# Rework of the sync-engine program: next-chunk prefetch of the activations and position tables, with separate semaphores

A Trainium2 kernel in raw Bass, reviewed for correctness before it was run.

## The reference

~~~python
import numpy as np
import jax
import jax.numpy as jnp
def _softmax(x, axis=-1):
    return jax.nn.softmax(x, axis=axis)
def _gelu(x):
    return jax.nn.gelu(x, approximate=True)
def _silu(x):
    return jax.nn.silu(x)
def _sigmoid(x):
    return jax.nn.sigmoid(x)
def _layernorm(x, axis=-1, eps=1e-05):
    m = jnp.mean(x, axis=axis, keepdims=True)
    v = jnp.var(x, axis=axis, keepdims=True)
    return (x - m) / jnp.sqrt(v + eps)
def _scatter_add(tgt, idx, src, axis=0):
    return tgt.at[idx].add(src)
def _segment_sum(src, seg, n):
    return jax.ops.segment_sum(src, seg, n)
kernel_name = 'mk_sandwich_d1_jaxref_r4_c8a413'
def setup_inputs(seed: int=0):
    np.random.seed(seed)
    _w = jnp.asarray
    def _L0_attn_setup():
        import jax, jax.numpy as jnp
        import numpy as np
        import math
        B, L, D, H = (2, 256, 256, 16)
        d = D // H
        key = jax.random.key(seed)
        ks = jax.random.split(key, 7)
        s = 1.0 / math.sqrt(D)
        sd = 1.0 / math.sqrt(d)
        return {'X': jax.random.normal(ks[0], (B, L, D), jnp.float32), 'q1_w': jax.random.normal(ks[1], (D, D), jnp.float32) * s, 'k1_w': jax.random.normal(ks[2], (D, D), jnp.float32) * s, 'k2_w': jax.random.normal(ks[3], (D, D), jnp.float32) * s, 'gw_w': jax.random.normal(ks[4], (1, d), jnp.float32) * sd, 'sw_w': jax.random.normal(ks[5], (1, d), jnp.float32) * sd, 'c_proj_w': jax.random.normal(ks[6], (D, D), jnp.float32) * s}
    _L0_attn_in = _L0_attn_setup()
    def _L0_ffn_setup():
        import jax, jax.numpy as jnp
        import numpy as np
        DIM = 256
        DEPTH = 2
        HEADS = 8
        DIM_HEAD = 64
        WINDOW = 128
        INNER = HEADS * DIM_HEAD
        HID = int(DIM * 4 * 2 / 3)
        B, N = (2, 2048)
        QK_SCALE = 8.0
        def shift_token(t):
            t1, t2 = jnp.split(t, 2, axis=-1)
            t2 = jnp.pad(t2, ((0, 0), (1, 0), (0, 0)))[:, :-1]
            return jnp.concatenate([t1, t2], axis=-1)
        def l2norm(t):
            return t / jnp.clip(jnp.linalg.norm(t, axis=-1, keepdims=True), 1e-12)
        def rotate_half(x):
            x1, x2 = jnp.split(x, 2, axis=-1)
            return jnp.concatenate([-x2, x1], axis=-1)
        def rotary_xpos(q, k):
            n = q.shape[-2]
            half_idx = jnp.arange(0, DIM_HEAD, 2, dtype=jnp.float32)
            inv_freq = 1.0 / 10000.0 ** (half_idx / DIM_HEAD)
            t = jnp.arange(n, dtype=jnp.float32)
            freqs = t[:, None] * inv_freq[None, :]
            freqs = jnp.concatenate([freqs, freqs], axis=-1)
            base = (half_idx + 0.4 * DIM_HEAD) / (1.4 * DIM_HEAD)
            power = (t - n // 2) / float(WINDOW // 2)
            scale = base[None, :] ** power[:, None]
            scale = jnp.concatenate([scale, scale], axis=-1)
            cos, sin = (jnp.cos(freqs), jnp.sin(freqs))
            q = q * cos * scale + rotate_half(q) * sin * scale
            k = k * cos / scale + rotate_half(k) * sin / scale
            return (q, k)
        def local_attention(q, k, v):
            b, h, n, d = q.shape
            w = n // WINDOW
            bq = q.reshape(b, h, w, WINDOW, d) * QK_SCALE
            bk = k.reshape(b, h, w, WINDOW, d)
            bv = v.reshape(b, h, w, WINDOW, d)
            def look_around(t):
                p = jnp.pad(t, ((0, 0), (0, 0), (1, 0), (0, 0), (0, 0)))
                return jnp.concatenate([p[:, :, :w], p[:, :, 1:]], axis=3)
            bk, bv = (look_around(bk), look_around(bv))
            bt = jnp.arange(n).reshape(w, WINDOW)
            btp = jnp.pad(bt, ((1, 0), (0, 0)), constant_values=-1)
            btk = jnp.concatenate([btp[:w], btp[1:]], axis=1)
            sim = jnp.einsum('bhwid,bhwjd->bhwij', bq, bk)
            i = bt[:, :, None]
            j = btk[:, None, :]
            mask = (i < j) | (i > j + WINDOW) | (j == -1)
            sim = jnp.where(mask, -jnp.finfo(sim.dtype).max, sim)
            attn = jax.nn.softmax(sim, axis=-1)
            out = jnp.einsum('bhwij,bhwjd->bhwid', attn, bv)
            return out.reshape(b, h, n, d)
        def _layer(x, wqkv, qs, ksc, wo, lg, lb, w1, b1, w2, b2):
            b, n, _ = x.shape
            h = shift_token(x)
            qkv = h @ wqkv
            q, k, v = jnp.split(qkv, 3, axis=-1)
            to_heads = lambda t: t.reshape(b, n, HEADS, DIM_HEAD).transpose(0, 2, 1, 3)
            q, k, v = (to_heads(q), to_heads(k), to_heads(v))
            q = l2norm(q) * qs
            k = l2norm(k) * ksc
            q, k = rotary_xpos(q, k)
            o = local_attention(q, k, v)
            o = o.transpose(0, 2, 1, 3).reshape(b, n, INNER)
            x = x + o @ wo
            h = shift_token(x)
            mu = h.mean(-1, keepdims=True)
            var = h.var(-1, keepdims=True)
            h = (h - mu) / jnp.sqrt(var + 1e-05) * lg + lb
            h = h @ w1 + b1
            a, g = jnp.split(h, 2, axis=-1)
            h = a * jax.nn.gelu(g, approximate=False)
            x = x + h @ w2 + b2
            return x
        key = jax.random.key(seed)
        ks = jax.random.split(key, 6)
        return {'x': jax.random.normal(ks[0], (B, N, DIM), jnp.float32), 'wqkv': jax.random.normal(ks[1], (DEPTH, DIM, 3 * INNER), jnp.float32) * 0.02, 'q_scale': jnp.ones((DEPTH, DIM_HEAD), jnp.float32), 'k_scale': jnp.ones((DEPTH, DIM_HEAD), jnp.float32), 'wo': jax.random.normal(ks[2], (DEPTH, INNER, DIM), jnp.float32) * 0.02, 'ln_g': jnp.ones((DEPTH, DIM), jnp.float32), 'ln_b': jnp.zeros((DEPTH, DIM), jnp.float32), 'w1': jax.random.normal(ks[3], (DEPTH, DIM, 2 * HID), jnp.float32) * 0.02, 'b1': jnp.zeros((DEPTH, 2 * HID), jnp.float32), 'w2': jax.random.normal(ks[4], (DEPTH, HID, DIM), jnp.float32) * 0.02, 'b2': jnp.zeros((DEPTH, DIM), jnp.float32)}
    _L0_ffn_in = _L0_ffn_setup()
    _d = {'L0_attn_X': _L0_attn_in['X'], 'L0_attn_q1_w': _L0_attn_in['q1_w'], 'L0_attn_k1_w': _L0_attn_in['k1_w'], 'L0_attn_k2_w': _L0_attn_in['k2_w'], 'L0_attn_gw_w': _L0_attn_in['gw_w'], 'L0_attn_sw_w': _L0_attn_in['sw_w'], 'L0_attn_c_proj_w': _L0_attn_in['c_proj_w'], 'L0_ffn_wqkv': _L0_ffn_in['wqkv'], 'L0_ffn_q_scale': _L0_ffn_in['q_scale'], 'L0_ffn_k_scale': _L0_ffn_in['k_scale'], 'L0_ffn_wo': _L0_ffn_in['wo'], 'L0_ffn_ln_g': _L0_ffn_in['ln_g'], 'L0_ffn_ln_b': _L0_ffn_in['ln_b'], 'L0_ffn_w1': _L0_ffn_in['w1'], 'L0_ffn_b1': _L0_ffn_in['b1'], 'L0_ffn_w2': _L0_ffn_in['w2'], 'L0_ffn_b2': _L0_ffn_in['b2']}
    _x0 = _d['L0_attn_X']
    _d['L0_attn_X'] = jax.random.normal(jax.random.fold_in(jax.random.key(seed), 1), (4, 1024, 256), dtype=_x0.dtype)
    del _x0
    return _d
def reference(L0_attn_X, L0_attn_q1_w, L0_attn_k1_w, L0_attn_k2_w, L0_attn_gw_w, L0_attn_sw_w, L0_attn_c_proj_w, L0_ffn_wqkv, L0_ffn_q_scale, L0_ffn_k_scale, L0_ffn_wo, L0_ffn_ln_g, L0_ffn_ln_b, L0_ffn_w1, L0_ffn_b1, L0_ffn_w2, L0_ffn_b2):
    def _L0_attn_ref(X, q1_w, k1_w, k2_w, gw_w, sw_w, c_proj_w):
        import jax, jax.numpy as jnp
        import numpy as np
        import math
        B, L, D, H = (2, 256, 256, 16)
        d = D // H
        b, l, dim = X.shape
        Q = (X @ q1_w.T).reshape(b, l, H, d)
        K = (X @ k1_w.T).reshape(b, l, H, d)
        V = X.reshape(b, l, H, d)
        W = K[..., :, None] * V[..., None, :]
        G = jax.nn.sigmoid(X.reshape(b, l, H, d) @ gw_w.T)
        G = jnp.clip(G, 1e-06, None)
        Gc = jnp.exp(jnp.clip(jnp.cumsum(jnp.log(G), axis=1), -30.0, 30.0)) + 1e-06
        Gc = Gc[..., None]
        R = jax.nn.silu(K @ sw_w.T)[..., None]
        Wc = jnp.cumsum(W * R / Gc, axis=1) * Gc
        O1 = jnp.einsum('blhd,blhde->blhe', Q, Wc)
        E = V[:, 1:] - O1[:, :-1]
        sqd = math.sqrt(d)
        Qm = Q[:, :-1] * (-1.0 / sqd)
        Qm = -jnp.where(Qm >= 0, Qm, 0.02 * Qm)
        K2 = X[:, :-1] @ k2_w.T
        K2 = jax.nn.sigmoid(K2 / math.sqrt(dim) * 0.02).reshape(b, l - 1, H, d)
        W2 = jnp.cumsum(K2[..., :, None] * E[..., None, :], axis=1)
        O2 = jnp.einsum('blhd,blhde->blhe', Qm, W2)
        O2 = jnp.concatenate([jnp.zeros_like(O2[:, :1]), O2], axis=1)
        out = (O1.reshape(b, l, dim) + O2.reshape(b, l, dim)) @ c_proj_w.T
        return out
    def _L0_ffn_ref(x, wqkv, q_scale, k_scale, wo, ln_g, ln_b, w1, b1, w2, b2):
        import jax, jax.numpy as jnp
        import numpy as np
        DIM = 256
        DEPTH = 2
        HEADS = 8
        DIM_HEAD = 64
        WINDOW = 128
        INNER = HEADS * DIM_HEAD
        HID = int(DIM * 4 * 2 / 3)
        B, N = (2, 2048)
        QK_SCALE = 8.0
        def shift_token(t):
            t1, t2 = jnp.split(t, 2, axis=-1)
            t2 = jnp.pad(t2, ((0, 0), (1, 0), (0, 0)))[:, :-1]
            return jnp.concatenate([t1, t2], axis=-1)
        def l2norm(t):
            return t / jnp.clip(jnp.linalg.norm(t, axis=-1, keepdims=True), 1e-12)
        def rotate_half(x):
            x1, x2 = jnp.split(x, 2, axis=-1)
            return jnp.concatenate([-x2, x1], axis=-1)
        def rotary_xpos(q, k):
            n = q.shape[-2]
            half_idx = jnp.arange(0, DIM_HEAD, 2, dtype=jnp.float32)
            inv_freq = 1.0 / 10000.0 ** (half_idx / DIM_HEAD)
            t = jnp.arange(n, dtype=jnp.float32)
            freqs = t[:, None] * inv_freq[None, :]
            freqs = jnp.concatenate([freqs, freqs], axis=-1)
            base = (half_idx + 0.4 * DIM_HEAD) / (1.4 * DIM_HEAD)
            power = (t - n // 2) / float(WINDOW // 2)
            scale = base[None, :] ** power[:, None]
            scale = jnp.concatenate([scale, scale], axis=-1)
            cos, sin = (jnp.cos(freqs), jnp.sin(freqs))
            q = q * cos * scale + rotate_half(q) * sin * scale
            k = k * cos / scale + rotate_half(k) * sin / scale
            return (q, k)
        def local_attention(q, k, v):
            b, h, n, d = q.shape
            w = n // WINDOW
            bq = q.reshape(b, h, w, WINDOW, d) * QK_SCALE
            bk = k.reshape(b, h, w, WINDOW, d)
            bv = v.reshape(b, h, w, WINDOW, d)
            def look_around(t):
                p = jnp.pad(t, ((0, 0), (0, 0), (1, 0), (0, 0), (0, 0)))
                return jnp.concatenate([p[:, :, :w], p[:, :, 1:]], axis=3)
            bk, bv = (look_around(bk), look_around(bv))
            bt = jnp.arange(n).reshape(w, WINDOW)
            btp = jnp.pad(bt, ((1, 0), (0, 0)), constant_values=-1)
            btk = jnp.concatenate([btp[:w], btp[1:]], axis=1)
            sim = jnp.einsum('bhwid,bhwjd->bhwij', bq, bk)
            i = bt[:, :, None]
            j = btk[:, None, :]
            mask = (i < j) | (i > j + WINDOW) | (j == -1)
            sim = jnp.where(mask, -jnp.finfo(sim.dtype).max, sim)
            attn = jax.nn.softmax(sim, axis=-1)
            out = jnp.einsum('bhwij,bhwjd->bhwid', attn, bv)
            return out.reshape(b, h, n, d)
        def _layer(x, wqkv, qs, ksc, wo, lg, lb, w1, b1, w2, b2):
            b, n, _ = x.shape
            h = shift_token(x)
            qkv = h @ wqkv
            q, k, v = jnp.split(qkv, 3, axis=-1)
            to_heads = lambda t: t.reshape(b, n, HEADS, DIM_HEAD).transpose(0, 2, 1, 3)
            q, k, v = (to_heads(q), to_heads(k), to_heads(v))
            q = l2norm(q) * qs
            k = l2norm(k) * ksc
            q, k = rotary_xpos(q, k)
            o = local_attention(q, k, v)
            o = o.transpose(0, 2, 1, 3).reshape(b, n, INNER)
            x = x + o @ wo
            h = shift_token(x)
            mu = h.mean(-1, keepdims=True)
            var = h.var(-1, keepdims=True)
            h = (h - mu) / jnp.sqrt(var + 1e-05) * lg + lb
            h = h @ w1 + b1
            a, g = jnp.split(h, 2, axis=-1)
            h = a * jax.nn.gelu(g, approximate=False)
            x = x + h @ w2 + b2
            return x
        for l in range(DEPTH):
            x = _layer(x, wqkv[l], q_scale[l], k_scale[l], wo[l], ln_g[l], ln_b[l], w1[l], b1[l], w2[l], b2[l])
        return x
    x = L0_attn_X
    x = x + _layernorm(_L0_attn_ref(_layernorm(x, axis=-1), L0_attn_q1_w, L0_attn_k1_w, L0_attn_k2_w, L0_attn_gw_w, L0_attn_sw_w, L0_attn_c_proj_w), axis=-1)
    x = x + _layernorm(_L0_ffn_ref(_layernorm(x, axis=-1), L0_ffn_wqkv, L0_ffn_q_scale, L0_ffn_k_scale, L0_ffn_wo, L0_ffn_ln_g, L0_ffn_ln_b, L0_ffn_w1, L0_ffn_b1, L0_ffn_w2, L0_ffn_b2), axis=-1)
    return x
_drawn_inputs = setup_inputs
def setup_inputs(seed=0):
    import zlib
    import numpy as np
    out = dict(_drawn_inputs(seed))
    spreads = {'L0_ffn_q_scale': (1.0, 0.6),
     'L0_ffn_k_scale': (1.0, 0.6),
     'L0_ffn_ln_g': (1.0, 0.6),
     'L0_ffn_ln_b': (0.0, 0.8),
     'L0_ffn_b1': (0.0, 0.8),
     'L0_ffn_b2': (0.0, 0.388)}
    factors = {'L0_attn_k2_w': 173.575, 'L0_ffn_w1': 2.791, 'L0_ffn_w2': 2.769}
    for name, (base, spread) in spreads.items():
        noise = np.random.default_rng([zlib.crc32(name.encode()), seed]).standard_normal(out[name].shape)
        drawn = base * np.exp(spread * noise) if base else spread * noise
        out[name] = jnp.asarray(drawn.astype(out[name].dtype))
    for name, factor in factors.items():
        out[name] = (out[name] * factor).astype(out[name].dtype)
    return out
~~~

## The kernel before

This version passed the check below.

Parts that the change does not touch are left out, as marked.

~~~python
from contextlib import ExitStack
import concourse.bass as bass
from concourse import mybir
F32 = mybir.dt.float32
ALU = mybir.AluOpType
ACT = mybir.ActivationFunctionType
AX = mybir.AxisListType
P = 128
D = 256
KD = D // P
BATCH, SEQ = 4, 1024
CHUNKS = SEQ // P
UNITS = 2
PAIRS = BATCH // UNITS
LH, LD = 16, 16
LPAD = 32
LT = LH * LPAD // P
LPT = LH // LT
DEPTH = 2
AH, AD = 8, 64
INNER = AH * AD
AT = INNER // P
HID = 682
HT = (HID + P - 1) // P
HLAST = HID - (HT - 1) * P
QK_SCALE = 8.0
SLOT_OF = (0, 2, 1, 3)
MASKED = -1e30
EPS = 1e-5
LAYER_PE = ["hT", "qk", "v", "qkT", "sa", "sb", "pa", "pb", "av", "oT", "wo", "xs", "h2T", "w1g", "w1a", "w2"]
LAYER_ACT = ["hT", "xph", "qk", "sq", "v", "qkT", "ea", "eb", "pa", "oT", "xph2", "h2T", "gelu"]
LAYER_DVE = ["ss", "ss_clip", "t2", "rot", "sc8", "ma", "nba", "mb", "nbb", "pb", "rden", "on", "x",
             "st_a", "st_b", "ln_agg", "ln_eps", "hn", "hid", "x2"]
LAYER_POOL = ["tab", "t1", "rnorm", "kn", "ln_rstd", "xb2"]
def layered(names):
    return [f"{n}{l}" for l in range(DEPTH) for n in names]
PE_STEPS = ["xT", "qT", "kT", "tok", "cum", "s1a", "s1b", "o1", "shift", "s2a", "s2b", "o2", "OT", "cproj"] \
    + layered(LAYER_PE)
ACT_STEPS = ["XT_halo", "XT", "QT", "QmT", "KT", "K2T", "K2tok", "egate", "lnG", "eL", "O1p", "OT"] \
    + layered(LAYER_ACT)
DVE_STEPS = ["ln0_stats", "ln0_agg", "ln0_eps", "X", "Qm", "K2T", "Ktok", "rdot", "rsum", "K2tok", "gsum", "e1", "sig",
             "G", "R", "Lmin", "Lclip", "Gc", "rGc", "u", "A1a", "A1b", "O1", "dS1", "S1", "En", "En0",
             "A2a", "A2b", "O", "dS2", "S2", "lnc_stats", "lnc_agg", "lnc_eps", "lnc", "mid_x",
             "lnz_stats", "lnz_agg", "lnz_eps", "z"] + layered(LAYER_DVE) \
    + ["lnf_stats", "lnf_agg", "lnf_eps", "lnf", "out"]
POOL_STEPS = ["ln0_rstd", "gdot", "Vu", "acc", "lnc_rstd", "lnz_rstd"] + layered(LAYER_POOL) + ["lnf_rstd"]
LAYER_STAGES = ["h", "qk", "v", "rot", "qkT", "sa", "sb", "pa", "pb", "av", "oT", "wo", "xs", "h2T",
                "w1g", "w1a", "w2"]
STAGES = [(s, None) for s in ("load", "ln0", "xT", "qT", "kT", "tok", "cum", "s1a", "s1b", "o1", "shift",
                              "s2a", "s2b", "o2", "OT", "cproj")] \
    + [(s, l) for l in range(DEPTH) for s in LAYER_STAGES] + [("out", None)]
ORDER = [(s, l, u) for s, l in STAGES for u in range(UNITS)]
class Done:
    def __init__(self, sems, steps):
        assert len(set(steps)) == len(steps)
        self.sems, self.steps, self.at = sems, steps, {n: i + 1 for i, n in enumerate(steps)}
    def value(self, step, chunk):
        return chunk * len(self.steps) + self.at[step]
def build(nc, x, xpos, q1T, k1T, k2T, gw, sw, cT, wqkv, qs, ks, wo, lg, lb, w1, b1, w2, b2, out):
    with ExitStack() as ctx:
        def sb(name, *shape):
            return ctx.enter_context(nc.sbuf_tensor(name, [P, *shape], F32))
        def sem(name):
            return ctx.enter_context(nc.semaphore(name))
        ident, shift, last, tri, ones = (sb(n, P) for n in ("ident", "shift", "last", "tri", "ones"))
        band = sb("band", 2 * P)
        heads = sb("heads", LPT * LD)
# ... lines 68 to 72 left out
        cw = sb("cw", KD, D)
        wqkv_s = [sb(f"wqkv{l}", KD, 3 * INNER) for l in range(DEPTH)]
        wo_s = [sb(f"wo{l}", AT, D) for l in range(DEPTH)]
        w1_s = [sb(f"w1_{l}", KD, 2 * HID) for l in range(DEPTH)]
        w2_s = [sb(f"w2_{l}", HT, D) for l in range(DEPTH)]
        scales = [sb(f"scales{l}", 4, AD) for l in range(DEPTH)]
        lgc, lbc = ([sb(f"{n}{l}", KD) for l in range(DEPTH)] for n in ("lgc", "lbc"))
# ... lines 80 to 85 left out
        XT = per_unit("XT", KD, P + 1)
# ... lines 87 to 93 left out
        prevK = [[sb(f"prevK{l}_{u}", AT, P) for u in range(UNITS)] for l in range(DEPTH)]
        prevV = [[sb(f"prevV{l}_{u}", INNER) for u in range(UNITS)] for l in range(DEPTH)]
        xph = [[sb(f"xph{l}_{u}", P) for u in range(UNITS)] for l in range(DEPTH)]
        xph2 = [[sb(f"xph2{l}_{u}", P) for u in range(UNITS)] for l in range(DEPTH)]
        st6 = per_unit("st6", 2, 6)
        mv = per_unit("mv", 2)
# ... lines 100 to 104 left out
        logG, lc, gc, rgc, uu = (per_unit(n, LH) for n in ("logG", "lc", "gc", "rgc", "uu"))
        ssq, rnorm = per_unit("ssq", 2 * AH), per_unit("rnorm", 2 * AH)
        sc8, mx, nb, den, rden = (per_unit(n, AH) for n in ("sc8", "mx", "nb", "den", "rden"))
        QT = [m[:, 0:516].rearrange("p (t n) -> p t n", t=LT) for m in mid]
        QmT = [m[:, 516:1032].rearrange("p (t n) -> p t n", t=LT) for m in mid]
        KT = [m[:, 1032:1544].rearrange("p (t n) -> p t n", t=LT) for m in mid]
        K2T = [m[:, 1544:2056].rearrange("p (t n) -> p t n", t=LT) for m in mid]
        qkraw = [m[:, 0:1024] for m in mid]
        qkrot = [m[:, 1024:2048] for m in mid]
        qkT = [m[:, 0:1024].rearrange("p (s t n) -> p s t n", s=2, t=AT) for m in mid]
        on = [m[:, 1024:1536] for m in mid]
        oT = [m[:, 1536:2048].rearrange("p (t n) -> p t n", t=AT) for m in mid]
        slA = [ctx.enter_context(nc.psum_tensor(f"slA{u}", [P, 1024], F32)) for u in range(UNITS)]
        slB = [ctx.enter_context(nc.psum_tensor(f"slB{u}", [P, 1024], F32)) for u in range(UNITS)]
        pe_done = Done([sem(f"pe_done{u}") for u in range(UNITS)], PE_STEPS)
        act_done = Done([sem(f"act_done{u}") for u in range(UNITS)], ACT_STEPS)
        dve_done = Done([sem(f"dve_done{u}") for u in range(UNITS)], DVE_STEPS)
        pool_done = Done([sem(f"pool_done{u}") for u in range(UNITS)], POOL_STEPS)
        x_in = [sem(f"x_in{u}") for u in range(UNITS)]
        kv_kept = [[sem(f"kv_kept{l}_{u}") for u in range(UNITS)] for l in range(DEPTH)]
        stored = [sem(f"stored{u}") for u in range(UNITS)]
        w_first, w_rest, stage_in, padded, made, made2 = (sem(n) for n in (
            "w_first", "w_rest", "stage_in", "padded", "made", "made2"))
        class Prog:
            def __init__(self, eng, done):
                self.eng, self.done, self.n = eng, done, [0] * UNITS
            def start(self, chunk, first):
                self.chunk, self.first, self.n = chunk, first, [0] * UNITS
            def wait(self, done, u, step):
                self.eng.wait_ge(done.sems[u], done.value(step, self.chunk))
            def wait_before(self, done, u, step):
                if not self.first:
                    self.eng.wait_ge(done.sems[u], done.value(step, self.chunk) - len(done.steps))
            def inc(self, u, step):
                assert self.done.steps[self.n[u]] == step, (self.done.steps[self.n[u]], step)
                self.n[u] += 1
                return self.done.sems[u], 1
        def walk(eng, prog, stage):
            with eng.Fori(0, PAIRS) as pair:
                prog.start(pair * CHUNKS, True)
                prog.pair, prog.c = pair, 0
                for s, l, u in ORDER:
                    stage(s, l, u)
                with eng.Fori(1, CHUNKS) as c:
                    prog.start(pair * CHUNKS + c, False)
                    prog.pair, prog.c = pair, c
                    for s, l, u in ORDER:
                        stage(s, l, u)
                for u in range(UNITS):
                    eng.wait_ge(stored[u], pair * (CHUNKS * 16) + CHUNKS * 16)
                    for l in range(DEPTH):
                        eng.wait_ge(kv_kept[l][u], pair * (CHUNKS * 32) + CHUNKS * 32)
        block = ctx.enter_context(nc.Block())
        @block.sync
        def _(sp):
            def load(dst, src, s):
                sp.dma_start(dst, src).then_inc(s, 16)
            for i, w in enumerate((q1T, k1T, k2T)):
                load(big[0][:, 512 * i:512 * i + 512].rearrange("p (k n) -> p k n", k=KD),
                     w.rearrange("(k p) n -> p k n", p=P), stage_in)
            load(gwb[:, :], gw.partition_broadcast(P), w_first)
            load(swb[:, :], sw.partition_broadcast(P), w_first)
            load(cw[:, :, :], cT.rearrange("(k p) n -> p k n", p=P), w_first)
            for l in range(DEPTH):
                load(wqkv_s[l][:, :, :], wqkv[l].rearrange("(k p) n -> p k n", p=P), w_rest)
                load(wo_s[l][:, :, :], wo[l].rearrange("(k p) n -> p k n", p=P), w_rest)
                load(w1_s[l][:, :, :], w1[l].rearrange("(k p) n -> p k n", p=P), w_rest)
                load(w2_s[l][:, 0:HT - 1, :], w2[l, 0:(HT - 1) * P].rearrange("(k p) n -> p k n", p=P), w_rest)
                load(w2_s[l][0:HLAST, HT - 1, :], w2[l, (HT - 1) * P:HID], w_rest)
                for i, s in ((0, qs), (2, ks)):
                    row = s[l].rearrange("(a n) -> a n", a=1)
                    half = AD // 2
                    load(scales[l][:, i, :], row.partition_broadcast(P), w_rest)
                    load(scales[l][:, i + 1, 0:half], row[:, half:AD].partition_broadcast(P), w_rest)
                    load(scales[l][:, i + 1, half:AD], row[:, 0:half].partition_broadcast(P), w_rest)
                load(b2b[l][:, :], b2[l].rearrange("(a n) -> a n", a=1).partition_broadcast(P), w_rest)
                with nc.allow_non_contiguous_dma("bias columns, once"):
                    load(lgc[l][:, :], lg[l].rearrange("(k p) -> p k", p=P), w_rest)
                    load(lbc[l][:, :], lb[l].rearrange("(k p) -> p k", p=P), w_rest)
                    for dst, o in ((b1a, 0), (b1g, HID)):
                        load(dst[l][:, 0:HT - 1], b1[l, o:o + (HT - 1) * P].rearrange("(k p) -> p k", p=P), w_rest)
                        load(dst[l][0:HLAST, HT - 1:HT],
                             b1[l, o + (HT - 1) * P:o + HID].rearrange("(p k) -> p k", k=1), w_rest)
            prog = Prog(sp, None)
            def stage(s, l, u):
                if s == "load":
                    prog.wait_before(dve_done, u, "mid_x")
                    prog.wait_before(pool_done, u, f"tab{DEPTH - 1}")
                    row = (prog.pair * UNITS + u) * SEQ + prog.c * P
                    sp.dma_start(xin[u][:, :], x[bass.ds(row, P), :]).then_inc(x_in[u], 16)
                    sp.dma_start(tab[u][:, :, :].rearrange("p a n -> p (a n)"),
                                 xpos[bass.ds(prog.c * P, P), :]).then_inc(x_in[u], 16)
                if s == "oT":
                    prog.wait(pe_done, u, f"av{l}")
                    sp.dma_start(prevK[l][u][:, :, :], qkT[u][:, 1, :, :]).then_inc(kv_kept[l][u], 16)
                    sp.dma_start(prevV[l][u][:, :], vcur[u][:, :]).then_inc(kv_kept[l][u], 16)
            walk(sp, prog, stage)
        @block.gpsimd
        def _(pool):
            g = nc.gpsimd
            for t, v in ((ident, 0.0), (shift, 0.0), (last, 0.0), (tri, 1.0), (ones, 1.0), (band, 0.0),
                         (row0, 1.0), (zero, 0.0), (mhalf, -0.5), (heads, 1.0)):
                g.memset(t[:, :], v).then_inc(made, 1)
            for t in (*Ktok, *K2tok, q1w, k1w, k2w):
                g.memset(t[:], 0.0).then_inc(made, 1)
            pool.wait_ge(made, 10 + 2 * UNITS + 3)
            def sel(t, pattern, base, mult, op, fill):
                g.affine_select(out=t, in_=t, pattern=pattern, base=base, channel_multiplier=mult,
                                compare_op=op, fill=fill).then_inc(made2, 1)
            sel(ident[:, :], [[-1, P]], 0, 1, ALU.not_equal, 1.0)
            sel(shift[:, :], [[-1, P]], 1, 1, ALU.not_equal, 1.0)
            sel(last[:, :], [[-1, P]], -(P - 1), 1, ALU.not_equal, 1.0)
            sel(tri[:, :], [[1, P]], 0, -1, ALU.is_ge, 0.0)
            sel(band[:, 0:P], [[1, P]], 0, -1, ALU.is_ge, MASKED)
            sel(band[:, P:2 * P], [[-1, P]], 0, 1, ALU.is_ge, MASKED)
            sel(row0[:, :], [[0, 1]], 0, 1, ALU.not_equal, 0.0)
            hv = heads[:, :].rearrange("p (h e) -> p h e", h=LPT)
            sel(hv, [[-LPAD, LPT], [0, LD]], 0, 1, ALU.is_ge, 0.0)
            pool.wait_ge(made2, 8)
            sel(hv, [[LPAD, LPT], [0, LD]], LPAD - 1, -1, ALU.is_ge, 0.0)
            pool.wait_ge(w_first, 16 * 3)
            pool.wait_ge(w_rest, 16 * 2 * 18)
            prog = Prog(pool, pool_done)
            W, WB, I = prog.wait, prog.wait_before, prog.inc
            def rstd_of(u, name):
                W(dve_done, u, name + "_eps")
                g.tensor_tensor(rstd[u][:, :], ve[u][:, :], mhalf[:, 0:1], ALU.pow).then_inc(*I(u, name + "_rstd"))
            def stage(s, l, u):
                if s == "ln0":
                    rstd_of(u, "ln0")
                elif s == "tok":
                    W(dve_done, u, "X")
                    g.tensor_tensor(scr2[u][:, :].rearrange("p (h d) -> p h d", h=LH),
                                    X[u][:, :].rearrange("p (h d) -> p h d", h=LH),
                                    gwb[:, None, :].to_broadcast([P, LH, LD]), ALU.mult).then_inc(*I(u, "gdot"))
                elif s == "cum":
                    W(dve_done, u, "u")
                    g.tensor_tensor(Vu[u][:, :].rearrange("p (h d) -> p h d", h=LH),
                                    X[u][:, :].rearrange("p (h d) -> p h d", h=LH),
                                    uu[u][:, :, None].to_broadcast([P, LH, LD]), ALU.mult).then_inc(*I(u, "Vu"))
                    prev = zero[:, 0:LH] if prog.first else acc[u][:, :]
                    g.tensor_tensor(acc[u][:, :], prev, logG[u][:, :], ALU.add).then_inc(*I(u, "acc"))
                elif s == "cproj":
                    rstd_of(u, "lnc")
                    rstd_of(u, "lnz")
                elif s == "h":
                    pool.wait_ge(x_in[u], (prog.chunk + 1) * 32)
                    g.tensor_tensor(tabl[u][:, :, :], tab[u][:, :, :], scales[l][:, :, :],
                                    ALU.mult).then_inc(*I(u, f"tab{l}"))
                elif s == "rot":
                    W(pool_done, u, f"tab{l}")
                    W(act_done, u, f"qk{l}")
                    g.tensor_tensor(qkrot[u].rearrange("p (s h d) -> p s h d", s=2, h=AH),
                                    qkraw[u].rearrange("p (s h d) -> p s h d", s=2, h=AH),
                                    tabl[u][:, 0:4:2, None, :].to_broadcast([P, 2, AH, AD]),
                                    ALU.mult).then_inc(*I(u, f"t1{l}"))
                    W(dve_done, u, f"ss_clip{l}")
                    g.tensor_tensor(rnorm[u][:, :], ssq[u][:, :], mhalf[:, :], ALU.pow).then_inc(*I(u, f"rnorm{l}"))
                    W(pool_done, u, f"rnorm{l}")
                    W(dve_done, u, f"rot{l}")
                    k = qkrot[u][:, INNER:2 * INNER].rearrange("p (h d) -> p h d", h=AH)
                    g.tensor_tensor(k, k, rnorm[u][:, AH:2 * AH, None].to_broadcast([P, AH, AD]),
                                    ALU.mult).then_inc(*I(u, f"kn{l}"))
                elif s == "xs":
                    W(dve_done, u, f"ln_eps{l}")
# ... lines 270 to 274 left out
                elif s == "out":
                    rstd_of(u, "lnf")
            walk(pool, prog, stage)
        @block.scalar
        def _(act):
            def A(out_, in_, func, **kw):
                return nc.scalar.activation(out_, in_, func, **kw)
            act.wait_ge(stage_in, 48)
            act.wait_ge(made, 10 + 2 * UNITS + 3)
            for i, w in enumerate((q1w, k1w, k2w)):
                A(w[:, :, :, 0:LD], big[0][:, 512 * i:512 * i + 512].rearrange("p (k h d) -> p k h d", k=KD, h=LH),
                  ACT.Copy).then_inc(padded, 1)
            act.wait_ge(padded, 3)
            act.wait_ge(made2, 9)
            act.wait_ge(w_rest, 16 * 2 * 18)
            prog = Prog(act, act_done)
            W, WB, I = prog.wait, prog.wait_before, prog.inc
            def stage(s, l, u):
                if s == "ln0":
                    WB(pe_done, u, "tok")
                    halo = zero[:, 0:KD, None] if prog.first else XT[u][:, :, P:P + 1]
                    A(XT[u][:, :, 0:1], halo, ACT.Copy).then_inc(*I(u, "XT_halo"))
                elif s == "xT":
                    W(pe_done, u, "xT")
                    W(act_done, u, "XT_halo")
                    A(XT[u][:, :, 1:P + 1], slA[u][:, 0:D].rearrange("p (k n) -> p k n", k=KD),
                      ACT.Copy).then_inc(*I(u, "XT"))
                elif s == "qT":
                    W(pe_done, u, "qT")
                    q = slB[u][:, :].rearrange("p (t n) -> p t n", t=LT)[:, :, 0:P + 1]
                    A(QT[u], q, ACT.Copy).then_inc(*I(u, "QT"))
                    A(QmT[u], q, ACT.Copy, scale=-1.0 / LD ** 0.5).then_inc(*I(u, "QmT"))
                elif s == "kT":
                    W(pe_done, u, "kT")
                    A(KT[u], slA[u][:, 0:512].rearrange("p (t n) -> p t n", t=LT), ACT.Copy).then_inc(*I(u, "KT"))
                    A(K2T[u], slA[u][:, 512:1024].rearrange("p (t n) -> p t n", t=LT), ACT.Tanh,
                      scale=0.01 / D ** 0.5).then_inc(*I(u, "K2T"))
                elif s == "tok":
                    W(pe_done, u, "tok")
                    A(K2tok[u][:, :, 0:LD], slB[u][:, 512:512 + D].rearrange("p (h d) -> p h d", h=LH), ACT.Tanh,
                      scale=0.01 / D ** 0.5).then_inc(*I(u, "K2tok"))
                    W(dve_done, u, "gsum")
                    A(ez[u][:, :], zz[u][:, :], ACT.Exp, scale=-1.0).then_inc(*I(u, "egate"))
                elif s == "cum":
                    W(dve_done, u, "G")
                    A(logG[u][:, :], gr[u][:, 0:LH], ACT.Ln).then_inc(*I(u, "lnG"))
                elif s == "s1a":
                    W(dve_done, u, "Lclip")
                    A(gc[u][:, :], lc[u][:, :], ACT.Exp).then_inc(*I(u, "eL"))
                elif s == "shift":
                    W(pe_done, u, "shift")
                    A(O1p[u][:, :], O1[u][:, :], ACT.Copy).then_inc(*I(u, "O1p"))
                elif s == "OT":
# ... lines 328 to 333 left out
                elif s == "qk":
                    W(pe_done, u, f"qk{l}")
                    if l:
                        act.wait_ge(kv_kept[l - 1][u], (prog.chunk + 1) * 32)
                    A(qkraw[u], slA[u][:, :], ACT.Copy).then_inc(*I(u, f"qk{l}"))
                    A(big[u][:, 0:1024], slA[u][:, :], ACT.Square).then_inc(*I(u, f"sq{l}"))
                elif s == "v":
                    W(pe_done, u, f"v{l}")
                    if l:
                        act.wait_ge(kv_kept[l - 1][u], (prog.chunk + 1) * 32)
                    elif not prog.first:
                        act.wait_ge(kv_kept[DEPTH - 1][u], prog.chunk * 32)
                    A(vcur[u][:, :], slB[u][:, 0:INNER], ACT.Copy).then_inc(*I(u, f"v{l}"))
                elif s == "qkT":
                    W(pe_done, u, f"qkT{l}")
                    A(qkT[u].rearrange("p s t n -> p (s t n)"), slA[u][:, :], ACT.Copy).then_inc(*I(u, f"qkT{l}"))
                elif s in ("pa", "pb") or s in ("sa", "sb"):
                    if s in ("sa", "sb"):
# ... lines 352 to 364 left out
                elif s == "oT":
                    W(pe_done, u, f"oT{l}")
                    A(oT[u].rearrange("p t n -> p (t n)"), slB[u][:, 0:INNER], ACT.Copy).then_inc(*I(u, f"oT{l}"))
                elif s == "xs":
                    W(pe_done, u, f"xs{l}")
# ... lines 370 to 383 left out
                elif s == "out":
                    W(dve_done, u, "out")
                    row = (prog.pair * UNITS + u) * SEQ + prog.c * P
                    act.dma_start(out[bass.ds(row, P), :], xo[u][:, :]).then_inc(stored[u], 16)
            walk(act, prog, stage)
        @block.tensor
        def _(pe):
# ... lines 391 to 396 left out
            W, WB, I = prog.wait, prog.wait_before, prog.inc
# ... lines 398 to 421 left out
            def stage(s, l, u):
                A, B = slA[u], slB[u]
                if s == "xT":
                    W(dve_done, u, "X")
                    WB(dve_done, u, f"hid{DEPTH - 1}")
                    for k in range(KD):
                        ins = tr(A[:, k * P:(k + 1) * P], X[u][:, k * P:(k + 1) * P], ident[:, :])
                    ins.then_inc(*I(u, "xT"))
                elif s == "qT":
                    W(act_done, u, "XT")
                    WB(dve_done, u, f"x2{DEPTH - 1}")
                    for t in range(LT):
                        for k in range(KD):
                            ins = mm(B[:, t * 256:t * 256 + P + 1],
                                     q1w[:, k, t * LPT:(t + 1) * LPT, :].rearrange("p h d -> p (h d)"),
                                     XT[u][:, k, :], start=k == 0, stop=k == KD - 1)
                    ins.then_inc(*I(u, "qT"))
                elif s == "kT":
                    for i, (w, c0) in enumerate(((k1w, 1), (k2w, 0))):
                        for t in range(LT):
                            for k in range(KD):
                                ins = mm(A[:, 512 * i + t * P:512 * i + (t + 1) * P],
                                         w[:, k, t * LPT:(t + 1) * LPT, :].rearrange("p h d -> p (h d)"),
                                         XT[u][:, k, c0:c0 + P], start=k == 0, stop=k == KD - 1)
                    ins.then_inc(*I(u, "kT"))
                elif s == "tok":
                    W(dve_done, u, "Qm")
                    for i, (w, c0) in enumerate(((k1w, 1), (k2w, 0))):
                        for k in range(KD):
                            ins = mm(B[:, 512 * i:512 * i + D], XT[u][:, k, c0:c0 + P], w[:, k, :, 0:LD],
                                     start=k == 0, stop=k == KD - 1)
                    ins.then_inc(*I(u, "tok"))
                elif s == "cum":
                    W(act_done, u, "lnG")
                    W(act_done, u, "K2T")
                    ins = mm(A[:, 0:LH], tri[:, :], logG[u][:, :], start=True, stop=prog.first)
                    if not prog.first:
                        WB(pool_done, u, "acc")
                        ins = mm(A[:, 0:LH], ones[:, :], acc[u][:, :], start=False, stop=True)
                    ins.then_inc(*I(u, "cum"))
                elif s == "s1a":
                    W(dve_done, u, "Lmin")
                    scores(u, slA, KT, QT, 1, (0, 1)).then_inc(*I(u, "s1a"))
                elif s == "s1b":
                    W(dve_done, u, "K2tok")
                    scores(u, slB, KT, QT, 1, (2, 3)).then_inc(*I(u, "s1b"))
                elif s == "o1":
                    W(dve_done, u, "A1b")
                    W(pool_done, u, "Vu")
                    read_out(u, slA, QT, 1, S1, Vu, Ktok).then_inc(*I(u, "o1"))
                elif s == "shift":
                    W(dve_done, u, "O1")
                    ins = mm(B[:, 0:D], shift[:, :], O1[u][:, :], start=True, stop=prog.first)
                    if not prog.first:
                        ins = mm(B[:, 0:D], last[:, :], O1p[u][:, :], start=False, stop=True)
                    ins.then_inc(*I(u, "shift"))
                elif s == "s2a":
                    W(dve_done, u, "dS1")
# ... lines 480 to 519 left out
                elif s == "qkT":
                    W(pool_done, u, f"kn{l}")
                    W(act_done, u, f"sq{l}")
                    for i in range(2 * AT):
                        ins = tr(A[:, i * P:(i + 1) * P], qkrot[u][:, i * P:(i + 1) * P], ident[:, :])
                    ins.then_inc(*I(u, f"qkT{l}"))
                elif s in ("sa", "sb"):
                    if s == "sa":
                        W(act_done, u, f"qkT{l}")
                        if not prog.first:
                            pe.wait_ge(kv_kept[l][u], prog.chunk * 32)
                    else:
                        W(act_done, u, f"v{l}")
# ... lines 533 to 554 left out
                elif s == "av":
                    W(act_done, u, f"pa{l}")
                    W(dve_done, u, f"pb{l}")
                    for h in range(AH):
# ... lines 559 to 562 left out
                        ins = mm(o, big[u][:, 256 * h + P:256 * h + 256], vcur[u][:, h * AD:(h + 1) * AD],
                                 start=prog.first, stop=True)
                    ins.then_inc(*I(u, f"av{l}"))
                elif s == "oT":
                    W(dve_done, u, f"on{l}")
                    for t in range(AT):
                        ins = tr(B[:, t * P:(t + 1) * P], on[u][:, t * P:(t + 1) * P], ident[:, :])
                    ins.then_inc(*I(u, f"oT{l}"))
                elif s == "wo":
                    W(act_done, u, f"oT{l}")
# ... lines 573 to 605 left out
        def _(dve):
            v = nc.vector
            dve.wait_ge(made2, 9)
            dve.wait_ge(padded, 3)
            dve.wait_ge(w_first, 16 * 3)
            dve.wait_ge(w_rest, 16 * 2 * 18)
            prog = Prog(dve, dve_done)
            W, WB, I = prog.wait, prog.wait_before, prog.inc
# ... lines 614 to 617 left out
            def ln_stats(u, src, name):
# ... lines 619 to 622 left out
                W(dve_done, u, name + "_agg")
                v.tensor_scalar(ve[u][:, :], mv[u][:, 1:2], EPS, None, ALU.add).then_inc(*I(u, name + "_eps"))
            def ln_apply(u, dst, src, name, step):
                W(dve_done, u, name + "_eps")
                W(pool_done, u, name + "_rstd")
                v.tensor_scalar(dst, src, mv[u][:, 0:1], rstd[u][:, 0:1], ALU.subtract,
                                ALU.mult).then_inc(*I(u, step))
            def masked(u, slot, half, step):
                v.tensor_tensor(big[u][:, 1024 * half:1024 * half + 1024].rearrange("p (h n) -> p h n", h=8),
                                slot[u][:, :].rearrange("p (h n) -> p h n", h=8),
                                tri[:, None, :].to_broadcast([P, 8, P]), ALU.mult).then_inc(*I(u, step))
            def grow_state(u, state, n):
                ds = slA[u][:, 512:768].rearrange("p (t n) -> p t n", t=LT)
                hm = heads[:, None, :].to_broadcast([P, LT, LPT * LD])
                tmp = scr[u][:, :].rearrange("p (t n) -> p t n", t=LT)
                v.tensor_tensor(tmp, ds, hm, ALU.mult).then_inc(*I(u, f"dS{n}"))
                W(dve_done, u, f"dS{n}")
                if prog.first:
                    v.tensor_copy(state[u][:, :, :], tmp).then_inc(*I(u, f"S{n}"))
                else:
                    v.tensor_tensor(state[u][:, :, :], state[u][:, :, :], tmp, ALU.add).then_inc(*I(u, f"S{n}"))
            def stage(s, l, u):
                A, B = slA[u], slB[u]
                if s == "ln0":
                    dve.wait_ge(x_in[u], (prog.chunk + 1) * 32)
                    WB(dve_done, u, "lnf")
                    WB(act_done, u, f"gelu{DEPTH - 1}")
                    ln_stats(u, xin[u][:, :], "ln0")
                    ln_apply(u, X[u][:, :], xin[u][:, :], "ln0", "X")
                elif s == "qT":
                    W(act_done, u, "QmT")
                    q = B[:, :].rearrange("p (t n) -> p t n", t=LT)[:, :, 0:P + 1]
                    v.scalar_tensor_tensor(QmT[u], q, -0.02 / LD ** 0.5, QmT[u], ALU.mult,
                                           ALU.max).then_inc(*I(u, "Qm"))
                elif s == "kT":
                    W(act_done, u, "K2T")
                    k2 = K2T[u]
                    v.tensor_scalar(k2, k2, 0.5, 0.5, ALU.mult, ALU.add).then_inc(*I(u, "K2T"))
                elif s == "tok":
                    W(pe_done, u, "tok")
                    k = heads_of(B[:, 0:D], LH)
                    v.tensor_copy(Ktok[u][:, :, 0:LD], k).then_inc(*I(u, "Ktok"))
                    v.tensor_tensor(heads_of(scr[u][:, :], LH), k, swb[:, None, :].to_broadcast([P, LH, LD]),
                                    ALU.mult).then_inc(*I(u, "rdot"))
                    W(dve_done, u, "rdot")
# ... lines 668 to 671 left out
                    v.tensor_scalar(k2, k2, 0.5, 0.5, ALU.mult, ALU.add).then_inc(*I(u, "K2tok"))
                    W(pool_done, u, "gdot")
                    v.tensor_reduce(zz[u][:, 0:LH], heads_of(scr2[u][:, :], LH), AX.X,
                                    ALU.add).then_inc(*I(u, "gsum"))
                    W(act_done, u, "egate")
                    v.tensor_scalar(ez[u][:, :], ez[u][:, :], 1.0, None, ALU.add).then_inc(*I(u, "e1"))
                    W(dve_done, u, "e1")
                    v.reciprocal(sig[u][:, :], ez[u][:, :]).then_inc(*I(u, "sig"))
                    W(dve_done, u, "sig")
                    v.tensor_scalar(gr[u][:, 0:LH], sig[u][:, 0:LH], 1e-6, None, ALU.max).then_inc(*I(u, "G"))
                    v.tensor_tensor(gr[u][:, LH:2 * LH], zz[u][:, LH:2 * LH], sig[u][:, LH:2 * LH],
                                    ALU.mult).then_inc(*I(u, "R"))
                elif s == "cum":
                    W(pe_done, u, "cum")
                    v.tensor_scalar(lc[u][:, :], A[:, 0:LH], 30.0, None, ALU.min).then_inc(*I(u, "Lmin"))
                    W(dve_done, u, "Lmin")
                    v.tensor_scalar(lc[u][:, :], lc[u][:, :], -30.0, None, ALU.max).then_inc(*I(u, "Lclip"))
                    W(act_done, u, "eL")
                    v.tensor_scalar(gc[u][:, :], gc[u][:, :], 1e-6, None, ALU.add).then_inc(*I(u, "Gc"))
                    W(dve_done, u, "Gc")
                    v.reciprocal(rgc[u][:, :], gc[u][:, :]).then_inc(*I(u, "rGc"))
# ... lines 693 to 700 left out
                elif s == "o1":
                    W(pe_done, u, "o1")
                    v.tensor_tensor(heads_of(O1[u][:, :], LH), heads_of(A[:, 0:D], LH),
                                    gc[u][:, :, None].to_broadcast([P, LH, LD]), ALU.mult).then_inc(*I(u, "O1"))
                    grow_state(u, S1, 1)
                elif s == "shift":
# ... lines 707 to 721 left out
                elif s == "cproj":
# ... lines 723 to 725 left out
                    W(dve_done, u, "lnc")
                    v.tensor_tensor(x1[u][:, :], scr[u][:, :], xin[u][:, :], ALU.add).then_inc(*I(u, "mid_x"))
                    W(dve_done, u, "mid_x")
                    ln_stats(u, x1[u][:, :], "lnz")
                    ln_apply(u, X[u][:, :], x1[u][:, :], "lnz", "z")
                elif s == "rot":
# ... lines 732 to 734 left out
                    W(dve_done, u, f"ss{l}")
                    v.tensor_scalar(ssq[u][:, :], ssq[u][:, :], 1e-24, None, ALU.max).then_inc(*I(u, f"ss_clip{l}"))
                    W(pool_done, u, f"tab{l}")
                    raw = qkraw[u].rearrange("p (s h a d) -> p s h a d", s=2, h=AH, a=2)
# ... lines 739 to 771 left out
                elif s == "av":
# ... lines 773 to 775 left out
                    v.tensor_tensor(heads_of(on[u], AH), heads_of(A[:, 0:INNER], AH),
                                    rden[u][:, :, None].to_broadcast([P, AH, AD]), ALU.mult).then_inc(*I(u, f"on{l}"))
                elif s == "wo":
                    W(pe_done, u, f"wo{l}")
                    W(act_done, u, f"xph{l}")
                    v.tensor_tensor(X[u][:, :], X[u][:, :], A[:, 0:D], ALU.add).then_inc(*I(u, f"x{l}"))
                elif s == "xs":
# ... lines 783 to 789 left out
                    W(dve_done, u, f"ln_agg{l}")
                    v.tensor_scalar(ve[u][:, :], mv[u][:, 1:2], EPS, None, ALU.add).then_inc(*I(u, f"ln_eps{l}"))
                    W(pool_done, u, f"ln_rstd{l}")
                    v.tensor_scalar(hn[u][:, 0:P], X[u][:, 0:P], mv[u][:, 0:1], rstd[u][:, 0:1],
# ... lines 794 to 809 left out
                elif s == "out":
# ... lines 811 to 814 left out
                    if not prog.first:
                        dve.wait_ge(stored[u], prog.chunk * 16)
                    v.tensor_tensor(xo[u][:, :], scr[u][:, :], x1[u][:, :], ALU.add).then_inc(*I(u, "out"))
            walk(dve, prog, stage)
def kernel(**inputs):
# ... lines 820 to 847 left out
    args = [nc.dram_tensor(n, a.shape, _mybir.dt.from_np(a.dtype), kind="ExternalInput").ap()
            for n, a in data.items()]
    args.append(nc.dram_tensor("out", (BATCH * SEQ, D), F32, kind="ExternalOutput").ap())
# ... lines 851 to 854 left out
~~~

## The change

The sync engine no longer follows the common stage walk. It fetches the next chunk's rows of `x` as soon as the current chunk's `mid_x` has released `xin`, and the next position table behind the last layer's `av` and K/V copies, once that layer's `tab` step has released `tab`, so that the `x` load can hide behind the attention layers. Activations and tables get separate semaphores, so layer norm waits only for `x`. Because `x` no longer arrives behind the K/V copies, the scalar engine takes an explicit wait on those copies before it reuses the shared `mid` buffer.

~~~diff
--- before.py
+++ after.py
@@ -45,9 +45,9 @@
     + ["lnf_stats", "lnf_agg", "lnf_eps", "lnf", "out"]
 POOL_STEPS = ["ln0_rstd", "gdot", "Vu", "acc", "lnc_rstd", "lnz_rstd"] + layered(LAYER_POOL) + ["lnf_rstd"]
 LAYER_STAGES = ["h", "qk", "v", "rot", "qkT", "sa", "sb", "pa", "pb", "av", "oT", "wo", "xs", "h2T",
                 "w1g", "w1a", "w2"]
-STAGES = [(s, None) for s in ("load", "ln0", "xT", "qT", "kT", "tok", "cum", "s1a", "s1b", "o1", "shift",
+STAGES = [(s, None) for s in ("ln0", "xT", "qT", "kT", "tok", "cum", "s1a", "s1b", "o1", "shift",
                               "s2a", "s2b", "o2", "OT", "cproj")] \
     + [(s, l) for l in range(DEPTH) for s in LAYER_STAGES] + [("out", None)]
 ORDER = [(s, l, u) for s, l in STAGES for u in range(UNITS)]
 class Done:
@@ -119,9 +119,9 @@
         pe_done = Done([sem(f"pe_done{u}") for u in range(UNITS)], PE_STEPS)
         act_done = Done([sem(f"act_done{u}") for u in range(UNITS)], ACT_STEPS)
         dve_done = Done([sem(f"dve_done{u}") for u in range(UNITS)], DVE_STEPS)
         pool_done = Done([sem(f"pool_done{u}") for u in range(UNITS)], POOL_STEPS)
-        x_in = [sem(f"x_in{u}") for u in range(UNITS)]
+        x_in, tab_in = ([sem(f"{n}{u}") for u in range(UNITS)] for n in ("x_in", "tab_in"))
         kv_kept = [[sem(f"kv_kept{l}_{u}") for u in range(UNITS)] for l in range(DEPTH)]
         stored = [sem(f"stored{u}") for u in range(UNITS)]
         w_first, w_rest, stage_in, padded, made, made2 = (sem(n) for n in (
             "w_first", "w_rest", "stage_in", "padded", "made", "made2"))
@@ -185,21 +185,38 @@
                         load(dst[l][:, 0:HT - 1], b1[l, o:o + (HT - 1) * P].rearrange("(k p) -> p k", p=P), w_rest)
                         load(dst[l][0:HLAST, HT - 1:HT],
                              b1[l, o + (HT - 1) * P:o + HID].rearrange("(p k) -> p k", k=1), w_rest)
             prog = Prog(sp, None)
-            def stage(s, l, u):
-                if s == "load":
-                    prog.wait_before(dve_done, u, "mid_x")
-                    prog.wait_before(pool_done, u, f"tab{DEPTH - 1}")
-                    row = (prog.pair * UNITS + u) * SEQ + prog.c * P
-                    sp.dma_start(xin[u][:, :], x[bass.ds(row, P), :]).then_inc(x_in[u], 16)
-                    sp.dma_start(tab[u][:, :, :].rearrange("p a n -> p (a n)"),
-                                 xpos[bass.ds(prog.c * P, P), :]).then_inc(x_in[u], 16)
-                if s == "oT":
-                    prog.wait(pe_done, u, f"av{l}")
-                    sp.dma_start(prevK[l][u][:, :, :], qkT[u][:, 1, :, :]).then_inc(kv_kept[l][u], 16)
-                    sp.dma_start(prevV[l][u][:, :], vcur[u][:, :]).then_inc(kv_kept[l][u], 16)
-            walk(sp, prog, stage)
+            def load_x(u, pair, c):
+                sp.dma_start(xin[u][:, :], x[bass.ds((pair * UNITS + u) * SEQ + c * P, P), :]).then_inc(x_in[u], 16)
+            def load_tab(u, c):
+                sp.dma_start(tab[u][:, :, :].rearrange("p a n -> p (a n)"),
+                             xpos[bass.ds(c * P, P), :]).then_inc(tab_in[u], 16)
+            def chunk(pair, c, following):
+                prog.start(pair * CHUNKS + c, False)
+                for l in range(DEPTH):
+                    if l == 0 and following:
+                        for u in range(UNITS):
+                            prog.wait(dve_done, u, "mid_x")
+                            load_x(u, *following)
+                    for u in range(UNITS):
+                        prog.wait(pe_done, u, f"av{l}")
+                        sp.dma_start(prevK[l][u][:, :, :], qkT[u][:, 1, :, :]).then_inc(kv_kept[l][u], 16)
+                        sp.dma_start(prevV[l][u][:, :], vcur[u][:, :]).then_inc(kv_kept[l][u], 16)
+                        if l == DEPTH - 1 and following:
+                            prog.wait(pool_done, u, f"tab{l}")
+                            load_tab(u, following[1])
+            for u in range(UNITS):
+                load_x(u, 0, 0)
+                load_tab(u, 0)
+            for pair in range(PAIRS):
+                with sp.Fori(0, CHUNKS - 1) as c:
+                    chunk(pair, c, (pair, c + 1))
+                chunk(pair, CHUNKS - 1, (pair + 1, 0) if pair < PAIRS - 1 else None)
+            for u in range(UNITS):
+                sp.wait_ge(stored[u], PAIRS * CHUNKS * 16)
+                for l in range(DEPTH):
+                    sp.wait_ge(kv_kept[l][u], PAIRS * CHUNKS * 32)
         @block.gpsimd
         def _(pool):
             g = nc.gpsimd
             for t, v in ((ident, 0.0), (shift, 0.0), (last, 0.0), (tri, 1.0), (ones, 1.0), (band, 0.0),
@@ -247,9 +264,9 @@
                 elif s == "cproj":
                     rstd_of(u, "lnc")
                     rstd_of(u, "lnz")
                 elif s == "h":
-                    pool.wait_ge(x_in[u], (prog.chunk + 1) * 32)
+                    pool.wait_ge(tab_in[u], (prog.chunk + 1) * 16)
                     g.tensor_tensor(tabl[u][:, :, :], tab[u][:, :, :], scales[l][:, :, :],
                                     ALU.mult).then_inc(*I(u, f"tab{l}"))
                 elif s == "rot":
                     W(pool_done, u, f"tab{l}")
@@ -300,8 +317,10 @@
                     A(XT[u][:, :, 1:P + 1], slA[u][:, 0:D].rearrange("p (k n) -> p k n", k=KD),
                       ACT.Copy).then_inc(*I(u, "XT"))
                 elif s == "qT":
                     W(pe_done, u, "qT")
+                    if not prog.first:
+                        act.wait_ge(kv_kept[DEPTH - 1][u], prog.chunk * 32)
                     q = slB[u][:, :].rearrange("p (t n) -> p t n", t=LT)[:, :, 0:P + 1]
                     A(QT[u], q, ACT.Copy).then_inc(*I(u, "QT"))
                     A(QmT[u], q, ACT.Copy, scale=-1.0 / LD ** 0.5).then_inc(*I(u, "QmT"))
                 elif s == "kT":
@@ -643,9 +662,9 @@
                     v.tensor_tensor(state[u][:, :, :], state[u][:, :, :], tmp, ALU.add).then_inc(*I(u, f"S{n}"))
             def stage(s, l, u):
                 A, B = slA[u], slB[u]
                 if s == "ln0":
-                    dve.wait_ge(x_in[u], (prog.chunk + 1) * 32)
+                    dve.wait_ge(x_in[u], (prog.chunk + 1) * 16)
                     WB(dve_done, u, "lnf")
                     WB(act_done, u, f"gelu{DEPTH - 1}")
                     ln_stats(u, xin[u][:, :], "ln0")
                     ln_apply(u, X[u][:, :], xin[u][:, :], "ln0", "X")
~~~

## The check

The check is the build for the chip, then a run in the instruction-level simulator with its race detector on. The run must end, and the outputs must be finite and agree with the reference within bounds. The ways it can end:

A. it passes
B. a data race: two accesses to the same memory (SBUF, PSUM or DRAM) that nothing orders, a PSUM bank conflict among them
C. a semaphore race: a wait that different increments can meet, or an increment or clear that is not ordered with a wait and can change what the wait sees
D. deadlock or hang: instructions wait on each other for ever, whether the build finds the cycle, the simulator stops, or the run times out
E. NaN or inf turns up in an output or on the way
F. wrong values: finite, but they differ from the reference by more than the check allows
G. a read of memory that was never written or still holds another tile's data, or an access out of bounds
H. the build refuses the kernel: no space, an operand or instruction that the hardware rules do not allow, or a check of the builder such as low-precision accumulation
I. the chip stops the program with an error

## The review, before the run

The main risk is ordering that the old late load gave by accident. Before, `x` for chunk c was issued on the SP queue after chunk c-1's K/V copies and after `av1` of both units. Now it is issued right after `mid_x` of chunk c-1. Anything that relied on "x has arrived" must have another edge.

**`mid` against the prevK copy (least trusted place).** The copy reads `qkT[u][:, 1]`, which is `mid` columns 512 to 1023. In the next chunk the first writers there are ACT's `QT` (0:516) and `QmT` (516:1032).
- The new `act.wait_ge(kv_kept[DEPTH - 1][u], prog.chunk * 32)` stands before both writes. After chunks 0..c-1 the semaphore holds exactly 32·c, and both copies must have landed.
- Chunk c's own layer-1 copies need `av1` of chunk c, which lies behind this wait, so they cannot meet it early.
- DVE's in-place `Qm` follows `W(act_done, u, "QmT")`. `KT` and `K2T` start at column 1032.
- Layer 0 to layer 1 keeps its `kv_kept[l - 1]` wait in `qk`.
- On the first chunk of a pair, the end of `walk` waits for all copies: 256, then 512.

**`vcur`, `prevK`, `prevV`.** `v` keeps its explicit waits. PE `sa` waits `kv_kept[l][u]` at chunk·32 before reading the kept K. SP rewrites the kept buffers only after `av{l}`, as before.

**`xin`.** The write for c+1 follows `prog.wait(dve_done, u, "mid_x")`. `mid_x` is the last visible reader, and the old code used the same release. `x1` carries the residual afterwards.

**`tab`.** Pool reads it in `tab0` and `tab1`. The reload follows `prog.wait(pool_done, u, f"tab{l}")` with l = 1, and that count includes `tab0`.

**`tabl`.** It is protected by Pool's DVE waits (`lnz_eps`, `ln_eps0`), not by the load.

**Counts.**
- `x_in` gets one DMA of 16 per chunk, and DVE waits (chunk+1)·16. The prologue supplies 16.
- Per pair, seven loop trips and the peeled chunk each issue the next load, except the very last. That is 1+7+1+7 = 16 loads for 16 chunks.
- `tab_in` has the same total, and Pool's two waits per chunk use the same threshold.
- Only one load per semaphore is in flight, because the next is issued after a consumer step that already waited for the previous one. No wait can be met by a mixture of increments.
- The final SP waits are 2·8·16 = 256 for `stored` and 512 for `kv_kept`. Both are reached.

**Deadlock.** SP's order within a chunk is `mid_x` u0, u1, then `av0` u0, u1, then `av1`/`tab1` u0, u1. That matches the order in which the other engines finish these steps. ACT's new wait needs only chunk c-1's copies, and SP issues them before it waits on anything of chunk c. At the pair boundary the loads for (1, 0) come out of chunk 7, and the other engines' end-of-pair waits need only chunk 7's copies and store.

**Indices.** In the loop, c+1 ≤ 7, so the last table row is 7·128+127 = 1023. The row for `x` is (pair·2+u)·1024 + (c+1)·128, and the boundary uses `(pair + 1, 0)`. The table restarts at 0, which is right for a new sequence.

**PSUM and `X`.** `xT` and `qT` still wait for the previous `hid1` and `x2`. DVE reaches `ln0` only after its own `out`. Within a pair the old load implied no compute step later than `av1`, and at the pair boundary every compute engine still waits for `stored` at the end of `walk`, so no bank guard was lost.

**Build.** Two more semaphores are small. Integer plus loop expression (`pair * CHUNKS + c` with a Python `pair`) is new here, since the earlier code had the expression on the left. `bass.ds` with a plain integer was already used for `xpos`. Shapes, dtypes and arithmetic do not change. A hidden line that still expects 32 per chunk on `x_in` would hang, but both visible consumers were updated.

Chances: A 88%, B 5%, C 1%, D 2%, E 0.5%, F 1%, G 0.5%, H 1.5%, I 0.5%.

Forecast: A

## The result

The version passed the check.

## An earlier try

An earlier version of this change failed with a data race:

~~~text
RaceCondition: Single-core race (core 0)
WRITE(mid0) without proper synchronization with prior op READ(mid0) that updates kv_kept1_0 to 16, but this WRITE only waited on kv_kept1_0 >= 0. The prior op is SDMA packets on HWDGE queue of SP (qSPDynamicHW) engines 0,1,2,3,4,5,6,7,8,9,10,11,12,13,14,15 (#52 on engine 0).
Prior Instruction I-138 :  SP DMACopy wait:S[pe_done0]>=R[SP_tmp_135] out=[dt.float32@prevK1_0_set:[[512, 128], [1, 512]]] in=[dt.float32@mid0_set+512:[[2056, 128], [1, 512]]] queue=qSPDynamicHW mode=Copy oob_is_err=True cce_op=AluOpType.bypass single_packet=False ant_dge_precooked=False  update:S[kv_kept1_0]+=16
Current Instruction I-943 : ACT Activation wait:S[pe_done0]>=R[Activation_tmp_940] out=[dt.float32@mid0_set:[[2056, 128], [1, 516]]] in=[dt.float32@slB0_set:[[1024, 128], [256, 4], [1, 129]], 0, 1, 0] func=ActivationFunctionType.Copy  update:S[act_done0]++1
~~~

From that version to this one:

~~~diff
--- before.py
+++ after.py
@@ -312,18 +312,20 @@
                     halo = zero[:, 0:KD, None] if prog.first else XT[u][:, :, P:P + 1]
                     A(XT[u][:, :, 0:1], halo, ACT.Copy).then_inc(*I(u, "XT_halo"))
                 elif s == "xT":
                     W(pe_done, u, "xT")
                     W(act_done, u, "XT_halo")
                     A(XT[u][:, :, 1:P + 1], slA[u][:, 0:D].rearrange("p (k n) -> p k n", k=KD),
                       ACT.Copy).then_inc(*I(u, "XT"))
                 elif s == "qT":
                     W(pe_done, u, "qT")
+                    if not prog.first:
+                        act.wait_ge(kv_kept[DEPTH - 1][u], prog.chunk * 32)
                     q = slB[u][:, :].rearrange("p (t n) -> p t n", t=LT)[:, :, 0:P + 1]
                     A(QT[u], q, ACT.Copy).then_inc(*I(u, "QT"))
                     A(QmT[u], q, ACT.Copy, scale=-1.0 / LD ** 0.5).then_inc(*I(u, "QmT"))
                 elif s == "kT":
                     W(pe_done, u, "kT")
                     A(KT[u], slA[u][:, 0:512].rearrange("p (t n) -> p t n", t=LT), ACT.Copy).then_inc(*I(u, "KT"))
                     A(K2T[u], slA[u][:, 512:1024].rearrange("p (t n) -> p t n", t=LT), ACT.Tanh,
                       scale=0.01 / D ** 0.5).then_inc(*I(u, "K2T"))
                 elif s == "tok":
~~~

## Which parts matter

Each of these was run through the same check:

- the change without its part at lines 189 to 201 (from `def stage(s, l, u):`) of the kernel before: deadlocked ("DeadlockException: Deadlock detected! / simulate(): machine quiescent with 16 timeline(s) still parked — deadlock: /   core 0 I-106: parked on SemWait { wait: SyncWait { sync_type: semaphore, id: 100, ant_name: Some("pe_done0"), wait_mode: sem_ge_reg, wait_value: None, wait_reg: Some("SP_tmp_103") }, receive_overhead_ns: 0 }")
- the change without its part at lines 251 to 251 (from `pool.wait_ge(x_in[u], (prog.chunk + 1) * 32)`) of the kernel before: deadlocked ("DeadlockException: Deadlock detected! / simulate(): machine quiescent with 11 timeline(s) still parked — deadlock: /   core 0 I-1025: parked on SemWait { wait: SyncWait { sync_type: semaphore, id: 100, ant_name: Some("pe_done0"), wait_mode: sem_ge_reg, wait_value: None, wait_reg: Some("Activation_tmp_1022") }, receive_overhead_ns: 8 }")

## Why

The place that decides this version is the reuse of `mid`. In SP, the `prevK` copy reads `qkT[u][:, 1, :, :]`, which is `mid` columns 512 to 1023. In the next chunk ACT writes `QT` (columns 0:516), then `QmT` (516:1032), into the same buffer.

In the kernel before, the order came through the load. SP issued the next chunk's `x` behind the copies on its queue, and DVE's wait on `x_in` led through `X`, `xT`, `XT` and PE's `qT` to ACT. The change issues `x` after `mid_x`, ahead of the layer copies, so that path says nothing about them any more.

The earlier try had the same code without the two new lines in ACT's `qT`, and it failed with "WRITE(mid0) without proper synchronization with prior op READ(mid0)". The tool shows `mid0_set+512` read for 512 columns and columns 0 to 515 written. The overlap is columns 512 to 515 for `QT`, and the rest falls under `QmT`.

The message says the read "updates kv_kept1_0 to 16", which is the first increment of that semaphore, so the copy is that of chunk 0, layer 1, unit 0. ACT's other visible wait on `kv_kept[DEPTH - 1]` inside a chunk, in `v` of layer 0, comes after `qT`, too late for this write.

The added line is `act.wait_ge(kv_kept[DEPTH - 1][u], prog.chunk * 32)`. Each chunk adds 2·16 = 32, so the threshold needs every copy of chunks 0 to c-1. The first chunk of a pair skips the line, but `walk` ends each pair with a wait for 256, then 512.

Two slips there, neither run:
- Placing the wait between `QT` and `QmT` would leave columns 512 to 515 exposed.
- Writing `(prog.chunk + 1) * 32` would hang. ACT's `qT` comes first in code order, and the SP copy of the same chunk waits for `av1`, which lies behind `qT`.

**Loads must be issued by the new SP program.** `"load"` is gone from `STAGES`. With the old SP stage kept, no branch ever issues a load. That run deadlocked, with SP parked on `pe_done0`. In code order DVE's `ln0` wait on `x_in` comes early and SP's `av` wait much later. DVE waits for a load that nobody issues, and PE and then SP wait behind it.

**Thresholds.** `x_in` now gains 16 per chunk. With Pool's old `(prog.chunk + 1) * 32` kept, the run deadlocked. By count, chunk 0 still passes, because the prefetch for chunk 1 brings `x_in` to 32. In chunk 1 Pool's `h` needs 64. Only 48 can be there, since the fourth load needs `mid_x` of chunk 2, which comes after Pool's `h` of chunk 1. The trip is counted from the code, not stated by the tool.

DVE's `ln0` keeping 32 was not run. It would block in chunk 0, because the second load waits for `mid_x`, which follows `ln0`.

**`xin` and `tab`.** `prog.wait(dve_done, u, "mid_x")` and `prog.wait(pool_done, u, f"tab{l}")` hold back each reload until its last visible reader is done. Leaving either out was not run.

**Totals.** Each unit gets 1+7+1+7 = 16 loads for 16 chunks, so no wait on `x_in` or `tab_in` lacks an increment.

The evidence does not settle whether the prefetch saves time. Nor does any run isolate the release waits on `mid_x` and `tab1`, or the peeled last chunk.

## On a chip

The Trainium skill's page "DMA: Bandwidth & Descriptors" says that only the full 16 of a completion increment means the data has landed, and the new waits ask for full multiples: on `x_in` and `tab_in` at most one load is in flight per unit, and on `kv_kept` the threshold covers both copies of every earlier chunk. Nothing shown ran on a chip, so how much load time the prefetch hides, and the accuracy there of the ScalarE functions, stay open.

## The review in hindsight

The forecast was right. The deciding step was its opening demand: "Anything that relied on "x has arrived" must have another edge." It led straight to `mid`, which the review named as the least trusted place, with the right columns (512 to 1023 read, 0:516 and 516:1032 written). It then closed the place by the new line: "After chunks 0..c-1 the semaphore holds exactly 32·c". The earlier try confirms that this place needs the line, since without it the race detector reported this pair of accesses.

The count "1+7+1+7 = 16 loads for 16 chunks" and the note that a consumer still expecting 32 per chunk would hang also held. The run with Pool's old threshold deadlocked.

No real flaw shows. For `tabl` it cited `lnz_eps` and `ln_eps0`, which do order the reuse. Pool's own `W(dve_done, u, f"rot{l}")` is a more direct edge. The 5% left on a data race fits the one place where the earlier try had indeed failed.

## What to carry to other kernels

When a load is moved earlier in a queue, list what its arrival used to imply: its semaphore may have been the only edge that ordered the reads of earlier DMAs on that queue against later writers. Give each such reuse its own wait on the earlier DMA's semaphore, placed before the first write that overlaps, even by a few columns. When a shared semaphore is split, recount the threshold at every consumer. A stale one may pass the first trip on a prefetched increment and hang on a later one.
